# A change to a kernel

A Trainium2 kernel in raw Bass. Each change is traced through the code before it is run; then its result is given, and at the end why.

## The inputs

From the reference program:

~~~python
kernel_name = 'mk_gps_d4_gnn_r16_3df359'
~~~

The reference program's inputs, by name, type and shape:

~~~text
x: float32 [512, 768]
src: int32 [16384]
dst: int32 [16384]
L0_gnn_W1: float32 [768, 6144]
L0_gnn_a_src1: float32 [8, 768]
L0_gnn_a_dst1: float32 [8, 768]
L0_gnn_b1: float32 [6144]
L0_gnn_W2: float32 [6144, 768]
L0_gnn_a_src2: float32 [1, 768]
L0_gnn_a_dst2: float32 [1, 768]
L0_gnn_b2: float32 [768]
L0_mix_ln1_g: float32 [768]
L0_mix_ln1_b: float32 [768]
L0_mix_qkv_w: float32 [768, 2304]
L0_mix_qkv_b: float32 [2304]
L0_mix_w_orf: float32 [12, 64, 384]
L0_mix_proj_w: float32 [768, 768]
L0_mix_proj_b: float32 [768]
L0_mix_ln2_g: float32 [768]
L0_mix_ln2_b: float32 [768]
L0_mix_fc1_w: float32 [768, 3072]
L0_mix_fc1_b: float32 [3072]
L0_mix_fc2_w: float32 [3072, 768]
L0_mix_fc2_b: float32 [768]
L0_ffn_input_ids: int32 [1, 128]
L0_ffn_gate_w: float32 [768, 8]
L0_ffn_gate_bias: float32 [8]
L0_ffn_w1: float32 [8, 768, 192]
L0_ffn_w2: float32 [8, 192, 768]
L0_ffn_w3: float32 [8, 768, 192]
L0_ffn_w1s: float32 [768, 192]
L0_ffn_w2s: float32 [192, 768]
L0_ffn_w3s: float32 [768, 192]
L1_gnn_W1: float32 [768, 768]
L1_gnn_a_src1: float32 [8, 96]
L1_gnn_a_dst1: float32 [8, 96]
L1_gnn_b1: float32 [768]
L1_gnn_W2: float32 [768, 768]
L1_gnn_a_src2: float32 [1, 768]
L1_gnn_a_dst2: float32 [1, 768]
L1_gnn_b2: float32 [768]
L1_mix_ln_gamma: float32 [768]
L1_mix_ln_beta: float32 [768]
L1_mix_w_qkv: float32 [2304, 768]
L1_mix_w_proj: float32 [768, 768]
L1_mix_b_proj: float32 [768]
L1_ffn_fc1_w: float32 [192, 768]
L1_ffn_fc1_b: float32 [192]
L1_ffn_fc2_w: float32 [768, 192]
L1_ffn_fc2_b: float32 [768]
L1_ffn_gate_pair: float32 [6, 2, 768]
L1_ffn_atom_in_w: float32 [5, 192, 768]
L1_ffn_atom_in_b: float32 [5, 192]
L1_ffn_atom_out_w: float32 [5, 768, 192]
L1_ffn_atom_out_b: float32 [5, 768]
L1_ffn_balance_bias: float32 [6, 2]
L2_gnn_W: float32 [768, 768]
L2_gnn_b: float32 [768]
L2_mix_Wq: float32 [768, 768]
L2_mix_bq: float32 [768]
L2_mix_Wk: float32 [768, 768]
L2_mix_bk: float32 [768]
L2_mix_Wv: float32 [768, 768]
L2_mix_bv: float32 [768]
L2_mix_Wo: float32 [768, 768]
L2_mix_bo: float32 [768]
L2_ffn_shared_gate: float32 [768, 1536]
L2_ffn_shared_up: float32 [768, 1536]
L2_ffn_shared_down: float32 [1536, 768]
L2_ffn_routed_gate: float32 [3, 768, 1536]
L2_ffn_routed_up: float32 [3, 768, 1536]
L2_ffn_routed_down: float32 [3, 1536, 768]
L2_ffn_router_w: float32 [768, 3]
L2_ffn_routing_bias: float32 [3]
L3_gnn_W: float32 [768, 768]
L3_gnn_b: float32 [768]
L3_mix_qkv_w: float32 [768, 2304]
L3_mix_qkv_b: float32 [2304]
L3_mix_proj_w: float32 [768, 768]
L3_mix_proj_b: float32 [768]
L3_mix_fc1_w: float32 [768, 3072]
L3_mix_fc1_b: float32 [3072]
L3_mix_fc2_w: float32 [3072, 768]
L3_mix_fc2_b: float32 [768]
L3_mix_ln1_w: float32 [768]
L3_mix_ln1_b: float32 [768]
L3_mix_ln2_w: float32 [768]
L3_mix_ln2_b: float32 [768]
L3_ffn_router_w: float32 [768, 8]
L3_ffn_w1: float32 [8, 768, 192]
L3_ffn_b1: float32 [8, 192]
L3_ffn_w2: float32 [8, 192, 768]
L3_ffn_b2: float32 [8, 768]
~~~

## The kernel

This version passes the check below. Parts that the changes do not touch are left out, as marked.

~~~python
from contextlib import ExitStack, contextmanager
import concourse.bass as bass
import numpy as np
from concourse import mybir
F32 = mybir.dt.float32
F32R = mybir.dt.float32r
BF16 = mybir.dt.bfloat16
I32 = mybir.dt.int32
I16 = mybir.dt.int16
ALU = mybir.AluOpType
ACT = mybir.ActivationFunctionType
AX_X = mybir.AxisListType.X
P = 128
N = 512
D = 768
KC = D // P
NT = N // P
# ... lines 18 to 22 left out
GAT = 8
# ... lines 24 to 39 left out
COL = {}
# ... lines 41 to 49 left out
class Side:
# ... lines 51 to 53 left out
    def due(self, sem, k=1):
        n = self.seen[sem.name] = self.seen.get(sem.name, 0) + k
        return n if self.i is None else self.i * self.per.get(sem.name, 0) + n
    def coming(self, sem):
        n = self.seen.get(sem.name, 0) + 1
        return n if self.i is None else self.i * self.per.get(sem.name, 0) + n
    def step(self, ins):
        ins.then_inc(self.own, 1)
        self.eng.wait_ge(self.own, self.due(self.own))
    @contextmanager
    def loop(self, what, n):
        key = f"{what}/{self.name}"
        self.per = self.events.get(key, {})
        before, held = dict(self.seen), dict(self.pending)
# ... lines 68 to 120 left out
def build(nc, t, out, only=None, LOOP_EVENTS={}):
# ... lines 122 to 129 left out
    ctx = ExitStack()
    with ctx:
        def sb(name, shape, dt=F32, where=ctx):
            return where.enter_context(nc.sbuf_tensor(name, shape, dt))
        def sem(name):
            return ctx.enter_context(nc.semaphore(name))
        raw = sb("raw", [P, 2, 3, KC, P])
        w_hi = sb("w_hi", [P, 2, 3, KC, P], F32R)
        w_lo = sb("w_lo", [P, 2, 3, KC, P], F32R)
# ... lines 139 to 150 stand in the diff
        u_lo = sb("u_lo", [P, KC, 2 * GAT], F32R)
        ident_r = sb("ident_r", [P, P], F32R)
        row = sb("row", [P, N])
        rows = sb("rows", [P, 2, D])
# ... lines 155 to 159 left out
        counts = sb("counts", [P, NT, N], I16)
        no_edge = sb("no_edge", [P, NT, N], BF16)
        junk = sb("junk", [1, 16])
        ident = sb("ident", [P, P])
        ones = sb("ones", [P, P])
# ... lines 165 to 167 left out
        al = sb("al", [P, 2, NT, GAT])
        gat_v = sb("gat_v", [P, 4, NT, GAT])
        gat_r = sb("gat_r", [P, 2, NT, 8])
        gat_inv = sb("gat_inv", [P, 2, NT])
        with ExitStack() as s:
            e_hi = sb("e_hi", [P, NT, N], F32R, s)
            e_lo = sb("e_lo", [P, NT, N], F32R, s)
        with ExitStack() as s:
            edge_w = [sb(f"edge_w{u}", [P, NT, N], F32, s) for u in range(2)]
        with ExitStack() as s:
# ... lines 178 to 188 left out
        with ExitStack() as s:
            u_rows = sb("u_rows", [P, 2, 2, D], F32, s)
            w1_last = sb("w1_last", [P, D], F32, s)
        with ExitStack() as s:
            k_n = sb("k_n", [P, 2, NT, P], F32, s)
            v_n = sb("v_n", [P, 2, NT, P + 2], F32, s)
            q_t = sb("q_t", [P, 2, N], F32, s)
# ... lines 196 to 198 left out
        with ExitStack() as s:
            gate_s = sb("gate_s", [P, 12, NT, 8], F32, s)
            comb_n = sb("comb_n", [P, NT, 16], F32, s)
            with ExitStack() as s2:
                comb_t = sb("comb_t", [16, N], F32, s2)
                sel = sb("sel", [16, 3 * D], F32, s2)
                sel_now = sb("sel_now", [16, D], F32, s2)
            with ExitStack() as s2:
# ... lines 207 to 211 left out
        ps = ctx.enter_context(nc.psum_tensor("ps", [P, 8, N], F32))
        scr_n = scr[:, :, :].rearrange("p k n -> p (k n)").rearrange("p (m d) -> p m d", m=NT)
        hidden = exp_1[0]
# ... lines 215 to 231 stand in the diff
            n = W1_EARLY + slot + slot // 4
            return [m for m in ((n, n + 1) if slot % 4 == 3 else (n,)) if m < GAT * KC]
        def v_at(group, m):
            u = 4 * group + m
            v = w1_ring[:, :, :].rearrange("p a d -> p (a d)")[:, u * 396:u * 396 + 396] if u < 7 else scr[:, 2, 0:396]
            return v.rearrange("p (h c) -> p h c", h=6)
        head_n = [v[:, :, :].rearrange("p k n -> p (k n)")[:, 0:2 * GAT * C2].rearrange(
            "p (m h c) -> p m h c", m=2, h=GAT) for v in head_f]
        loaded, edges_in, rows_in, sel_in = (sem(n) for n in ("loaded", "edges_in", "rows_in", "sel_in"))
        orf_in = [sem(f"orf_in{b}") for b in range(2)]
        k2_made, q2_made = sem("k2_made"), sem("q2_made")
        setup_done = sem("setup_done")
        hot_made, hot_used = sem("hot_made"), sem("hot_used")
        pool_done = sem("pool_done")
        raw_in = [sem(f"raw_in{b}") for b in range(6)]
        w_high, w_split, w_used = sem("w_high"), sem("w_split"), sem("w_used")
        raw_used = sem("raw_used")
        tile_for = {"act": sem("tile_for_act"), "dve": sem("tile_for_dve")}
        bank_free = {r: [sem(f"bank_free_by_{r}{b}") for b in range(8)] for r in ("act", "dve")}
        act_to_dve, act_to_pe = sem("act_to_dve"), sem("act_to_pe")
        dve_to_act, dve_to_pe = sem("dve_to_act"), sem("dve_to_pe")
        rows_free, orf_free = sem("rows_free"), sem("orf_free")
        act_own, dve_own = sem("act_own"), sem("dve_own")
        stored = sem("stored")
        w1_in = [sem(f"w1_in{b}") for b in range(W1_RING)]
        u_rows_in = [sem(f"u_rows_in{b}") for b in range(2)]
        w1_free, u_high, u_split = sem("w1_free"), sem("u_high"), sem("u_split")
        nodes_made, diag_made = sem("nodes_made"), sem("diag_made")
        exps_made, e_raw, e_split = sem("exps_made"), sem("e_raw"), sem("e_split")
        logits_out, row_terms, row_sets = sem("logits_out"), sem("row_terms"), sem("row_sets")
        exps_merged, inv_made = sem("exps_merged"), sem("inv_made")
# ... lines 263 to 265 left out
        def _(sp):
# ... lines 267 to 272 left out
            for n, (first, count, whole, before) in enumerate(stretches):
# ... lines 274 to 277 left out
                freed, freed_turns = raw_used if whole else w_split, before + count
                with sp.Fori(1, count) as i:
                    for b in range(6):
                        sp.wait_ge(freed, i * 6 + (before * 6 + b - 5))
                        load(i + first, b)
        @block.gpsimd
        def _(pool):
# ... lines 285 to 288 left out
            pool.iota(iota[:, :], pattern=[[1, N]], base=0, channel_multiplier=0).then_inc(setup_done, 1)
            pool.memset(ones[:, :], 1.0).then_inc(setup_done, 1)
# ... lines 291 to 309 left out
        def _(pe):
# ... lines 311 to 316 left out
            def done(mm, b, reader):
                mm.then_inc(tile_for[reader], 1)
                S.pending[b] = reader
# ... lines 320 to 426 left out
            def norm(since=None):
# ... lines 428 to 437 left out
                for j in range(KC):
                    pe.wait_ge(act_to_pe, S.due(act_to_pe))
# ... lines 440 to 448 left out
            def first_norm(e):
# ... lines 450 to 457 left out
                if e % 2 == 0 and 0 <= j < KC:
                    if j == 0:
                        use(7)
                    pe.wait_ge(act_to_pe, S.due(act_to_pe))
# ... lines 462 to 503 left out
            def x_to_nodes(units):
                for u in units:
                    half, w = divmod(u, KC)
# ... lines 507 to 709 left out
            def experts(X, what, n, per_chunk):
                def expert(first):
                    turn_t(X, "act", normed, last=False)
                    if first:
                        combine_rows()
                    pe.wait_ge(dve_to_pe, S.due(dve_to_pe))
                    if not per_chunk:
                        use(6)
                        done(pe.matmul(ps[:, 6], sel_now[:, 0:P], comb_t[:, :], start=True, stop=True), 6, "dve")
                    for g in range(2):
                        for j in range(3):
                            blocks()
                            f = 3 * g + j
                            tile_t(f, g, j, X, "dve")
                            if per_chunk:
                                use(6)
                                done(pe.matmul(ps[:, 6], sel_now[:, f * P:f * P + P], comb_t[:, :], start=True, stop=True),
                                     6, "dve")
                            blocks_used(1, False)
                    turn_t(H, "dve", chunks_due())
                expert(True)
                with S.loop(what, n - 1):
                    expert(False)
# ... lines 733 to 770 left out
            def gat_logits():
                pe.wait_ge(u_split, S.due(u_split))
                use(6)
                for k in range(KC):
                    pe.wait_ge(dve_to_pe, plain[k])
                    mm = mm3(ps[0:2 * GAT, 6], u_hi[:, k], u_lo[:, k], A[0][:, k], A[1][:, k], k == 0, k == KC - 1)
# ... lines 777 to 782 left out
            def gat_source(h):
# ... lines 784 to 787 left out
                done(pe.matmul(ps[:, b], gat_sel[0:16, h], row[0:16, :], start=True, stop=True), b, "dve")
            def gat_targets(half, b):
                pe.wait_ge(row_terms, half + 1)
                use(b)
                for m in range(NT):
                    mm = pe.transpose(ps[0:8, b, m * P:m * P + P], gat_r[:, half, m], ident[:, :])
                done(mm, b, "dve")
            def gat_head_rows(h):
                pe.wait_ge(row_sets, h // 4 + 1)
                for r in range(2):
                    b = (6 if h % 2 else 2) + r
                    use(b)
                    if owed[0]:
# ... lines 801 to 813 stand in the diff
                            mm = mm3(ps[:, b, 0:384].rearrange("p (j c) -> p j c", j=3), A[0][:, k, c], A[1][:, k, c],
                                     w_hi[:, g, :, k], w_lo[:, g, :, k], k == 0, k == KC - 1)
# ... lines 816 to 818 left out
            def gat_product(h):
                b = h % 2
                use(b)
                for k in range(NT):
                    pe.wait_ge(dve_to_pe, S.due(dve_to_pe))
                for m in range(NT):
                    for k in range(NT):
                        mm = pe.matmul(ps[:, b, m * P:m * P + C2], e_one[h % 4](k)[:, m * P:m * P + P],
                                       head_n[k // 2][:, k % 2, h], start=k == 0, stop=k == NT - 1, skip_group_check=True)
                done(mm, b, "dve")
                S.pending[b] = "act"
# ... lines 830 to 897 left out
            if part("mix1"):
                since = linear_attention(B, "attention1")
                gat_logits()
                def beside_projection(f, half=False):
                    if (f, half) == (4, True):
                        gat_source(4)
                        gat_source(5)
                    if (f, half) == (5, True):
                        gat_targets(0, 1)
                    if (f, half) == (5, False):
                        gat_source(6)
                        gat_source(7)
                        gat_head_rows(0)
# ... lines 911 to 917 left out
                        gat_source(3)
                turn_t(H, "dve", since, last=False, behind_chunk=behind_chunk, after=beside_projection,
# ... lines 920 to 935 stand in the diff
                acc_n = acc[:, :, :].rearrange("p k n -> p (k n)").rearrange("p (m d) -> p m d", m=NT)
                transposes(lambda m, j: acc_n[:, m, j * P:j * P + P], "act")
# ... lines 938 to 942 left out
            if part("ffn1"):
# ... lines 944 to 950 left out
                def class_gates():
                    pe.wait_ge(dve_to_pe, S.due(dve_to_pe))
                    for k in range(KC):
                        mm = pe.matmul(ps[:, 6, 0:30], ones[:, :], aux[:, k % 4, (k // 4) * 32:(k // 4) * 32 + 30],
# ... lines 955 to 984 left out
                for f in range(KC):
                    use(f)
                    for k in range(2):
                        if f == 0:
                            pe.wait_ge(act_to_pe, S.due(act_to_pe))
# ... lines 990 to 1039 left out
            if part("ffn3"):
# ... lines 1041 to 1060 left out
                for n in range(3):
                    for f in range(KC):
                        q = 6 * n + f
                        whole_block(turn + n, f)
                        if q < 16:
                            use(f)
                            c = slice(64 * (q // 2), 64 * (q // 2) + 64)
                            for k in range(KC):
                                if q == 0:
                                    pe.wait_ge(act_to_pe, S.due(act_to_pe))
# ... lines 1071 to 1076 left out
                for n in range(3):
                    if n == 0:
                        pe.wait_ge(act_to_pe, S.due(act_to_pe))
# ... lines 1080 to 1098 left out
                pe.wait_ge(act_to_pe, S.due(act_to_pe))
# ... lines 1100 to 1103 left out
        def _(act):
# ... lines 1105 to 1107 left out
            def freed(ins, b):
                ins.then_inc(bank_free["act"][b], 1)
                act.wait_ge(bank_free["act"][b], S.due(bank_free["act"][b]))
            def mark(sem):
                marks[0] = (marks[0] + 1) % 7
                act.activation(junk[:, marks[0]:marks[0] + 1], ones[0:1, 0:1], ACT.Copy).then_inc(sem, 1)
# ... lines 1114 to 1126 left out
            def norm(src, dst, X, beta=None):
                for j in range(KC):
# ... lines 1129 to 1131 left out
                    act.activation(aux[:, j % 4], scr[:, j], ACT.Square).then_inc(act_to_pe, 1)
                act.wait_ge(dve_to_act, S.due(dve_to_act))
                act.activation(row[:, :], row[:, :], ACT.Sqrt).then_inc(act_to_dve, 1)
                if X:
                    for j in range(KC):
                        act.wait_ge(dve_to_act, S.due(dve_to_act))
                        bias = {"bias": col(beta, j)} if beta else {}
                        act.activation(X[0][:, j], dst[:, j], ACT.Identity, **bias).then_inc(act_to_dve, 1)
            def norm_twice(beta):
                for j in range(KC):
# ... lines 1142 to 1144 left out
                    act.activation(aux[:, j % 4], scr[:, j], ACT.Square).then_inc(act_to_pe, 1)
# ... lines 1146 to 1149 left out
                for j in range(KC):
                    act.wait_ge(dve_to_act, S.due(dve_to_act))
                    act.activation(B[0][:, j], acc[:, j], ACT.Identity, bias=col(beta, j)).then_inc(act_to_dve, 1)
# ... lines 1153 to 1165 left out
            def edge_weights():
                act.wait_ge(tile_for["act"], S.due(tile_for["act"], 2))
                for m in range(NT):
# ... lines 1169 to 1172 left out
                    e2 = act.activation(aux[:, q + 1], ps[:, 3], ACT.Exp, bias=nv[:, 3, m:m + 1])
                    if m < NT - 1:
                        e2.then_inc(act_to_dve, 1)
                    else:
                        freed(e2, 3)
# ... lines 1178 to 1180 left out
            def head_output(bias, from_psum=False):
                for s in range(KC + 1):
                    if s < KC:
# ... lines 1184 to 1190 left out
                        act.activation(aux[:, q], src, ACT.Exp, bias=bias(s))
                        r = act.activation(aux[:, q + 1], src, ACT.Relu, bias=bias(s))
# ... lines 1193 to 1197 left out
                    if s >= 1:
                        act.wait_ge(dve_to_act, S.due(dve_to_act))
                        act.activation(H[0][:, s - 1], scr[:, s - 1], ACT.Identity, bias=-1.0).then_inc(act_to_dve, 1)
# ... lines 1201 to 1207 stand in the diff
            def next_w1(used):
                for n in used:
                    if n + W1_RING < GAT * KC:
                        act.wait_ge(w1_free, n + 2)
                        load_w1(n + W1_RING)
                    if n % KC == KC - 1 and n // KC + 2 < GAT:
                        act.wait_ge(w1_free, n + 2)
                        load_u_rows(n // KC + 2)
            def first_w1():
                act.wait_ge(w1_free, 1)
# ... lines 1218 to 1224 left out
            def gelu_turn(i, slots=True):
                for j in range(KC):
                    if j == 3 and not slots:
                        act.wait_ge(w1_free, GAT * KC + 1)
                        act.copy(u_hi[:, :, :], u_all[:, :, :]).then_inc(u_high, 1)
                    act.wait_ge(tile_for["act"], S.due(tile_for["act"]))
                    S.step(act.activation(ps[:, j], ps[:, j], ACT.Gelu_apprx_tanh, bias=col("L0_mix_fc1_b", i * KC + j)))
# ... lines 1232 to 1234 left out
                if slots:
                    for j in range(KC):
# ... lines 1237 to 1255 stand in the diff
                freed(e2, b + 1)
                act.wait_ge(bank_free["act"][b], S.due(bank_free["act"][b]))
                mark(act_to_dve)
            def gat_scaled(h):
                accn = acc[:, :, :].rearrange("p k n -> p (k n)").rearrange("p (m d) -> p m d", m=NT)
                act.wait_ge(inv_made, h + 1)
                for m in range(NT):
                    ins = act.activation(accn[:, m, h * C1:h * C1 + C1], ps[:, h % 2, m * P:m * P + C1], ACT.Identity,
                                         scale=gat_inv[:, h % 2, m:m + 1])
                freed(ins, h % 2)
# ... lines 1266 to 1268 left out
            def head_weights(h):
                act.wait_ge(tile_for["act"], S.due(tile_for["act"], 2))
                for m in range(NT):
                    q = 2 * (m % 2)
                    e1 = act.activation(aux[:, q], ps[:, 6], ACT.Exp, bias=al[:, 0, m, h:h + 1])
                    if m == NT - 1:
                        freed(e1, 6)
                    e2 = act.activation(aux[:, q + 1], ps[:, 7], ACT.Exp, bias=nv[:, 3, m:m + 1])
                    if m < NT - 1:
                        e2.then_inc(exps_made, 1)
                    else:
                        freed(e2, 7)
# ... lines 1281 to 1287 left out
            def head_elu(h):
                for s in range(KC + 1):
                    if s < KC:
# ... lines 1291 to 1293 left out
                        act.activation(ps[:, s], ps[:, s], ACT.Relu, bias=b).then_inc(act_to_dve, 1)
                    if s >= 1:
                        act.wait_ge(dve_to_act, S.due(dve_to_act))
                        act.activation(H[0][:, s - 1], ps[:, s - 1], ACT.Identity, bias=-1.0).then_inc(act_to_dve, 1)
            def x_nodes():
                for u in range(2 * KC):
                    half, w = divmod(u, KC)
# ... lines 1301 to 1359 left out
            def experts(what, n):
                with S.loop(what, n) as i:
                    gated_high(KC)
# ... lines 1363 to 1368 left out
            def router_exp():
                act.wait_ge(dve_to_act, S.due(dve_to_act))
                act.activation(gate_s[:, 1], gate_s[:, 0], ACT.Exp).then_inc(act_to_dve, 1)
# ... lines 1372 to 1383 left out
            if "mix0" in parts:
# ... lines 1385 to 1397 left out
                for h in range(GAT):
                    head_elu(h)
                    if h + 1 < GAT:
                        aggregate_high()
                    if h + 2 < GAT:
# ... lines 1403 to 1409 left out
            if "ffn0" in parts:
                load_rows(ROW_L1)
# ... lines 1412 to 1417 stand in the diff
                S.step(act.activation(gate_s[:, 4], gate_s[:, 3], ACT.Ln))
                mark(act_to_dve)
# ... lines 1420 to 1428 stand in the diff
                gated_high(2)
            norm_twice("L1_mix_ln_beta")
            if "mix1" in parts:
                load_rows(ROW_KV1)
# ... lines 1433 to 1448 stand in the diff
                load_rows(ROW_L1B)
                act.wait_ge(dve_to_act, S.due(dve_to_act))
                features_n()
                edge_weights()
            if "ffn1" in parts:
# ... lines 1454 to 1461 left out
                act.activation(rt[:, 3, 0:6], rt[:, 2, 0:6], ACT.Exp).then_inc(act_to_dve, 1)
                act.activation(junk[:, 7:8], ones[0:1, 0:1], ACT.Gelu)
                for q in range(2):
                    act.wait_ge(tile_for["act"], S.due(tile_for["act"]))
                    freed(act.activation(scr[:, q], ps[:, q], ACT.Gelu, bias=col("L1_ffn_in_b", q)), q)
                    mark(act_to_pe)
# ... lines 1468 to 1480 left out
            if "ffn2" in parts:
                norm(x, acc, A)
                act.wait_ge(dve_to_act, S.due(dve_to_act))
                act.activation(gate_s[:, 2, :, 0:3], gate_s[:, 1, :, 0:3], ACT.Exp, scale=-1.0).then_inc(act_to_dve, 1)
# ... lines 1485 to 1496 left out
            if "ffn3" in parts:
# ... lines 1498 to 1507 left out
                act.activation(gate_s[:, 2], gate_s[:, 1], ACT.Exp).then_inc(act_to_dve, 1)
# ... lines 1509 to 1513 left out
                for q in range(16):
                    act.wait_ge(tile_for["act"], S.due(tile_for["act"]))
                    c, c0 = slice(q % 8 * 64, q % 8 * 64 + 64), 64 * (q // 2)
                    freed(act.activation(hidden[:, q // 8, c], ps[:, q % 6, c0:c0 + 64], ACT.Gelu_apprx_tanh,
                                         bias=col("L3_ffn_b1", q)), q % 6)
# ... lines 1519 to 1535 left out
        def _(dve):
# ... lines 1537 to 1540 left out
            def freed(ins, b):
                ins.then_inc(bank_free["dve"][b], 1)
                dve.wait_ge(bank_free["dve"][b], S.due(bank_free["dve"][b]))
            def mark(sem):
                marks[0] = (marks[0] + 1) % 7
                dve.memset(junk[:, 8 + marks[0]:9 + marks[0]], 0.0).then_inc(sem, 1)
# ... lines 1547 to 1549 left out
            def low(X, j, v, beta=None):
                dve.wait_ge(act_to_dve, S.due(act_to_dve))
                if beta:
                    dve.scalar_tensor_tensor(out=X[1][:, j], in0=v, scalar=col(beta, j), in1=X[0][:, j], op0=ALU.add,
                                             op1=ALU.subtract).then_inc(dve_to_pe, 1)
                    return
                dve.tensor_tensor(X[1][:, j], v, X[0][:, j], ALU.subtract).then_inc(dve_to_pe, 1)
# ... lines 1557 to 1676 left out
            def diagonals(v, block):
                dve.tensor_tensor(aux[:, :, block * P:block * P + P], ident[:, :].unsqueeze(1).to_broadcast([P, NT, P]),
                                  v.unsqueeze(2).to_broadcast([P, NT, P]), ALU.mult).then_inc(dve_to_pe, 1)
# ... lines 1680 to 1696 left out
            def edge_weights():
                def low_e(m):
                    dve.tensor_tensor(e_lo[:, m], scr[:, m], e_hi[:, m], ALU.subtract).then_inc(dve_to_pe, 1)
# ... lines 1700 to 1715 left out
            def head_output(from_psum=False):
                for s in range(KC + 2):
# ... lines 1718 to 1727 left out
                    if s >= 2:
                        j = s - 2
                        dve.wait_ge(act_to_dve, S.due(act_to_dve))
                        dve.scalar_tensor_tensor(out=H[1][:, j], in0=scr[:, j], scalar=-1.0, in1=H[0][:, j], op0=ALU.add,
                                                 op1=ALU.subtract).then_inc(dve_to_pe, 1)
            def attention_vectors(blocks):
                for n in blocks:
# ... lines 1735 to 1737 left out
                    dve.wait_ge(w1_in[n % W1_RING], (n // W1_RING + 1) * 16)
# ... lines 1739 to 1743 left out
                    ins.then_inc(w1_free, 1)
                    dve.wait_ge(w1_free, n + 2)
            def head_diag(v, block):
                dve.tensor_tensor(diag[:, :, block * P:block * P + P], ident[:, :].unsqueeze(1).to_broadcast([P, NT, P]),
                                  v.unsqueeze(2).to_broadcast([P, NT, P]), ALU.mult).then_inc(diag_made, 1)
# ... lines 1749 to 1766 left out
            def head_low(m):
                if m != NT - 2:
                    dve.wait_ge(exps_made, S.due(exps_made))
                dve.tensor_tensor(e_lo[:, m], scr[:, m], e_hi[:, m], ALU.subtract).then_inc(e_split, 1)
# ... lines 1771 to 1854 left out
            def performer():
# ... lines 1856 to 1885 left out
                def out_low(c):
                    dve.wait_ge(act_to_dve, S.due(act_to_dve))
                    dve.tensor_tensor(H[1][:, c], aux[:, 3], H[0][:, c], ALU.subtract).then_inc(dve_to_pe, 1)
# ... lines 1889 to 1918 left out
            def linear_attention(what, eps):
# ... lines 1920 to 1925 left out
                with S.loop(what, 3) as i:
# ... lines 1927 to 1958 left out
                    for g in range(2):
                        dve.wait_ge(act_to_dve, S.due(act_to_dve))
                        f = bass.ds(2 * i + g, 1)
                        dve.tensor_tensor(H[1][:, f].rearrange("p o n -> p (o n)"), aux[:, 2 + g],
                                          H[0][:, f].rearrange("p o n -> p (o n)"), ALU.subtract).then_inc(dve_to_pe, 1)
# ... lines 1964 to 1973 left out
            def experts(what, n, limit, per_chunk, beside=None):
                def expert(i):
                    dve.tensor_copy(sel_now[:, :], sel[:, bass.ds(i * D, D)]).then_inc(dve_to_pe, 1) if per_chunk else \
                        dve.tensor_copy(sel_now[:, 0:P], sel[:, bass.ds(i * P, P)]).then_inc(dve_to_pe, 1)
                    if not per_chunk:
                        dve.wait_ge(tile_for["dve"], S.due(tile_for["dve"]))
                        freed(dve.tensor_copy(row[:, :], ps[:, 6]), 6)
                    if beside:
                        beside(2 * i)
                    for j in range(KC):
                        if per_chunk:
                            clamped(j, j, limit)
                        else:
                            dve.wait_ge(tile_for["dve"], S.due(tile_for["dve"]))
                            freed(dve.tensor_tensor(scr[:, j], scr[:, j], ps[:, j], ALU.mult), j)
                            dve.tensor_tensor(scr[:, j], scr[:, j], row[:, :], ALU.mult).then_inc(dve_to_act, 1)
                        if j >= 1:
                            low(H, j - 1, scr[:, j - 1])
                    low(H, KC - 1, scr[:, KC - 1])
                    if beside:
                        beside(2 * i + 1)
                    add_t(x)
                if beside:
                    for i in range(n):
                        expert(i)
                else:
                    with S.loop(what, n) as i:
                        expert(i)
            def gat_vectors(blocks):
                for k in blocks:
                    if k == 0:
                        dve.wait_ge(rows_in, S.due(rows_in, 16))
# ... lines 2006 to 2012 stand in the diff
                            S.step(ins)
                    ins.then_inc(w1_free, 1)
                    dve.wait_ge(w1_free, GAT_W1 + 2 + k)
                if KC - 1 in blocks:
                    mark(rows_free)
            most, total, top, src_02 = (gat_v[:, n] for n in range(4))
# ... lines 2019 to 2034 left out
            def gat_terms(half):
                c = slice(4 * half, 4 * half + 4)
# ... lines 2037 to 2039 left out
                dve.tensor_tensor(gat_r[:, half, :, 0:4], al[:, 1, :, c], top[:, :, c], ALU.subtract)
                S.step(dve.scalar_tensor_tensor(out=gat_r[:, half, :, 4:8], in0=al[:, 1, :, c], scalar=0.2, in1=top[:, :, c],
                                                op0=ALU.mult, op1=ALU.subtract))
# ... lines 2043 to 2056 stand in the diff
                        dve.wait_ge(exps_merged, S.due(exps_merged))
                        dve.scalar_tensor_tensor(out=e, in0=e, scalar=1.0, in1=counts[:, m - 1], op0=ALU.min, op1=ALU.mult)\
                           .then_inc(dve_to_pe, 1)
            def gat_inverse(h):
                inv = gat_inv[:, h % 2]
                dve.wait_ge(tile_for["dve"], S.due(tile_for["dve"]))
                S.step(dve.tensor_scalar(inv, ps[:, h % 2, :].rearrange("p (m c) -> p m c", m=NT)[:, :, C1], 1e-16, None, ALU.add))
                dve.reciprocal(inv, inv).then_inc(inv_made, 1)
# ... lines 2065 to 2071 left out
            def best(src, eq, mask):
                S.step(dve.tensor_reduce(nv[:, 8], src, AX_X, ALU.max))
                S.step(dve.tensor_tensor(eq, src, nv[:, 8, :].unsqueeze(2).to_broadcast(list(src.shape)), ALU.is_equal))
                S.step(dve.scalar_tensor_tensor(out=eq, in0=eq, scalar=-100.0, in1=gate_s[:, 11, :, 0:src.shape[2]],
                                                op0=ALU.mult, op1=ALU.add))
                S.step(dve.tensor_reduce(nv[:, 8], eq, AX_X, ALU.min))
                S.step(dve.tensor_tensor(mask, eq,
                                         nv[:, 8, :].unsqueeze(2).to_broadcast(list(src.shape)), ALU.is_equal))
            def numbers():
                for e in range(8):
                    dve.memset(gate_s[:, 11, :, e:e + 1], float(e))
# ... lines 2083 to 2086 left out
            def router_logits(n):
                dve.wait_ge(tile_for["dve"], S.due(tile_for["dve"]))
                freed(dve.tensor_copy(row[0:n, :], ps[0:n, 6]), 6)
# ... lines 2090 to 2096 stand in the diff
                best(rank, tmp, mask)
                S.step(dve.tensor_tensor(two, two, mask, ALU.add))
                S.step(dve.tensor_tensor(two, two, score, ALU.mult))
                S.step(dve.tensor_reduce(nv[:, 9], two, AX_X, ALU.add))
                S.step(dve.tensor_scalar(nv[:, 9], nv[:, 9], 1e-6 if n == 8 else 0.0, None, ALU.max))
# ... lines 2102 to 2107 stand in the diff
            dve.wait_ge(edges_in, 32)
            dve.wait_ge(setup_done, n_setup)
            dve.tensor_copy(src_f[:, :], src_i[:, :])
# ... lines 2111 to 2126 left out
            if "mix0" in parts:
# ... lines 2128 to 2145 left out
                dve.tensor_tensor(u_lo[:, :, :], u_all[:, :, :], u_hi[:, :, :], ALU.subtract).then_inc(u_split, 1)
# ... lines 2147 to 2166 left out
                for h in range(GAT):
# ... lines 2168 to 2174 left out
                    for u in range(2 * NT):
# ... lines 2176 to 2180 left out
                        if h + 1 == GAT and u >= NT:
# ... lines 2182 to 2185 left out
                for m in range(NT):
                    dve.wait_ge(act_to_dve, S.due(act_to_dve))
                    dve.tensor_tensor(bn[1][:, m], accn[:, m], bn[0][:, m], ALU.subtract)
# ... lines 2189 to 2191 left out
            if "ffn0" in parts:
# ... lines 2193 to 2195 left out
                S.step(dve.tensor_scalar(gate_s[:, 1], gate_s[:, 0], -1.0, None, ALU.mult))
                dve.tensor_tensor(gate_s[:, 1], gate_s[:, 1], gate_s[:, 0], ALU.max).then_inc(dve_to_act, 1)
                dve.wait_ge(act_to_dve, S.due(act_to_dve))
                dve.tensor_scalar(gate_s[:, 3], gate_s[:, 2], 1.0, None, ALU.add).then_inc(dve_to_act, 1)
                dve.wait_ge(act_to_dve, S.due(act_to_dve))
                dve.scalar_tensor_tensor(out=gate_s[:, 5], in0=gate_s[:, 0], scalar=0.0, in1=gate_s[:, 4], op0=ALU.max,
                                         op1=ALU.add).then_inc(dve_to_act, 1)
                dve.wait_ge(act_to_dve, S.due(act_to_dve))
# ... lines 2204 to 2215 stand in the diff
                for j in range(2):
                    low(H, j, scr[:, j])
# ... lines 2218 to 2237 left out
            if "gnn1" in parts:
                gat_maxima(6)
                gat_maxima(7)
                gat_terms(1)
# ... lines 2242 to 2250 stand in the diff
                features_n(lambda m: terms(sn, m))
                source_row()
# ... lines 2253 to 2258 left out
            if "ffn1" in parts:
                norm(x, acc, None, 1e-5)
                g3 = small[:, :, GP:GP + 12]
                for k in range(KC):
                    o = aux[:, k % 4, (k // 4) * 32:(k // 4) * 32 + 30]
                    xk = acc[:, k, 0:NCLS]
                    dve.tensor_tensor(o[:, 0:12].rearrange("p (n r) -> p n r", r=2), g3[:, k].rearrange("p (n r) -> p n r", r=2),
                                      xk.unsqueeze(2).to_broadcast([P, NCLS, 2]), ALU.mult)
# ... lines 2267 to 2301 left out
                bias = COL["L1_ffn_in_b"] + 2
# ... lines 2303 to 2411 left out
def weight_stream(v, parts):
# ... lines 2413 to 2438 left out
    if "gnn0" in parts:
        w1, w2 = v["L0_gnn_W1"], v["L0_gnn_W2"]
# ... lines 2441 to 2509 left out
def lay_out(v, parts):
# ... lines 2511 to 2517 left out
    rows = np.zeros((NROWS, 2, D), np.float32)
    rows[0:8, 0], rows[0:8, 1] = v["L0_gnn_a_src1"], v["L0_gnn_a_dst1"]
    rows[ROW_L0B, 0], rows[ROW_L0B, 1] = v["L0_gnn_a_src2"][0], v["L0_gnn_a_dst2"][0]
    rows[ROW_L1, 0], rows[ROW_L1, 1] = v["L1_gnn_a_src1"].reshape(D), v["L1_gnn_a_dst1"].reshape(D)
    rows[ROW_L1B, 0], rows[ROW_L1B, 1] = v["L1_gnn_a_src2"][0], v["L1_gnn_a_dst2"][0]
    rows[ROW_KV0] = v["L0_mix_qkv_b"].reshape(3, D)[1:]
    rows[ROW_KV2, 0], rows[ROW_KV2, 1] = v["L2_mix_bk"], v["L2_mix_bv"]
    rows[ROW_KV3] = v["L3_mix_qkv_b"].reshape(3, D)[1:]
# ... lines 2526 to 2560 left out
~~~

## The check

Each version is built for the chip and then run in the instruction-level simulator with its race detector on. The run must end, and the outputs must be finite and agree with the reference within bounds. A version can fail by a data race, a semaphore race, a deadlock, NaN or inf, wrong values, a read of memory that it has not written, or a refusal by the build. The simulator fills memory that was never written with NaN and refuses most reads of bytes that still belong to an earlier tile.

## Change 1, to the kernel above

~~~diff
--- before.py
+++ after.py
@@ -139,12 +139,16 @@
         x = sb("x", [P, KC, N])
         acc = sb("acc", [P, KC, N])
         scr = sb("scr", [P, KC, N])
+        with ExitStack() as s:
+            aux_r = sb("aux_r", [P, 4, N], F32R, s)
         aux = sb("aux", [P, 4, N])
         with ExitStack() as s:
             A, B, H = ((sb(f"{n}_hi", [P, KC, N], F32R, s), sb(f"{n}_lo", [P, KC, N], F32R, s)) for n in "ABH")
         exp_02, head_f, exp_1 = ((sb(f"{n}_0", [P, KC, N]), sb(f"{n}_1", [P, KC, N])) for n in ("exp_02", "head_f", "exp_1"))
         with ExitStack() as s:
             x_n = sb("x_n", [P, NT, D], F32R, s)
+        with ExitStack() as s:
+            ring_r = sb("ring_r", [P, 4, D], F32R, s)
         w1_ring = sb("w1_ring", [P, 4, D])
         u_all = sb("u_all", [P, KC, 2 * GAT])
         u_hi = sb("u_hi", [P, KC, 2 * GAT], F32R)
@@ -215,17 +219,19 @@
         counts_f = exp_02[0]
         spread = w1_ring[:, :, :].rearrange("p a d -> p (a d)")[:, 0:NT * N].rearrange("p (m n) -> p m n", m=NT)
         elu_exp = exp_02[1]
+        gat_sel_r = ring_r[:, :, :].rearrange("p a d -> p (a d)")[:, NT * N:NT * N + GAT * P].rearrange("p (h c) -> p h c", h=GAT)
+        gat_set = aux_r[0:8, :, :]
         gat_sel = w1_ring[:, :, :].rearrange("p a d -> p (a d)")[:, NT * N:NT * N + GAT * P].rearrange("p (h c) -> p h c", h=GAT)
         e_one = [lambda m: edge_w[0][:, m], lambda m: exp_1[0][:, m], lambda m: exp_1[1][:, m], lambda m: spread[:, m]]
-        e_slope = [lambda m: edge_w[1][:, m], lambda m: exp_1[m // 2][:, 4 + m % 2], lambda m: exp_02[0][:, m],
-                   lambda m: exp_02[1][:, m]]
-        slope_of = [0, 1, 0, 1, 2, 3, 0, 1]
+        e_slope = [lambda m: edge_w[1][:, m], lambda m: exp_1[m // 2][:, 4 + m % 2]]
         GAT_W1 = GAT * KC
         x_n_lo = A[0][:, :, :].rearrange("p k n -> p (k n)").rearrange("p (m d) -> p m d", m=NT)
         diag = scr[:, 4:6].rearrange("p a n -> p (a n)").rearrange("p (m c) -> p m c", m=NT)
         def w1_slot(n):
             return w1_ring[:, n] if n < 4 else w1_last[:, :]
         W1_RING, W1_EARLY = 5, 4
+        def gat_w1(k):
+            return w1_ring[:, k] if k < 4 else head_f[k - 4][:, :, :].rearrange("p k n -> p (k n)")[:, 0:D]
         def w1_loads(slot):
             return len([n for n in range(GAT_W1) if n % W1_RING == slot])
         def w1_blocks_at(slot):
@@ -801,13 +807,14 @@
                         pe.matmul(ps[0:2, b, 0:2], ones_b[:, :], ones_b[:, :], start=True, stop=True,
                                   skip_group_check=True).then_inc(w_used, owed[0])
                         owed[0] = 0
-                    done(pe.matmul(ps[:, b], gat_sel[0:8, 4 * r + h % 4], aux[0:8, 2 + h // 4], start=True, stop=True), b, "act")
+                    pe.matmul(ps[:, b], gat_sel_r[0:8, 4 * r + h % 4], gat_set[:, 2 + h // 4], start=True, stop=False)
+                    done(pe.matmul(ps[:, b], gat_sel_r[0:8, 4 * r + h % 4], gat_set[:, h // 4], start=False, stop=True), b, "act")
             def gat_features(between):
                 for g in range(2):
                     blocks(3)
                     for m in range(NT):
                         t = 4 * g + m
-                        b = (0, 1, 4, 5)[t % 4]
+                        b = (0, 1, 4, 5, 4, 5, 4, 5)[t]
                         use(b)
                         c = slice(m * P, m * P + P)
                         for k in range(KC):
@@ -920,16 +927,21 @@
                        halfway=lambda f: beside_projection(f, True))
             if part("gnn1"):
                 def beside_features(t):
-                    if t == 1:
+                    if t == 0:
                         gat_targets(1, 4)
-                    if t in (1, 2):
-                        gat_head_rows(t)
+                    if t in (0, 1, 3):
+                        gat_head_rows((1, 2, None, 3)[t])
+                    if t == 5:
+                        pe.wait_ge(act_to_pe, S.due(act_to_pe))
+                    if t in (5, 6):
+                        gat_product(t - 5)
+                        gat_head_rows(t - 1)
                 gat_features(beside_features)
-                gat_head_rows(3)
-                pe.wait_ge(act_to_pe, S.due(act_to_pe))
-                for h in range(GAT):
+                for h in range(2, GAT):
+                    if h == 4:
+                        pe.wait_ge(act_to_pe, S.due(act_to_pe))
                     gat_product(h)
-                    if h + 4 < GAT:
+                    if h < 4:
                         gat_head_rows(h + 4)
                 unpend()
                 pe.wait_ge(act_to_pe, S.due(act_to_pe))
@@ -1201,7 +1213,7 @@
             def load_w1(n):
                 act.dma_start(w1_slot(n % W1_RING), t["w1"][n]).then_inc(w1_in[n % W1_RING], 16)
             def load_gat_w1(k):
-                act.dma_start(w1_ring[:, k % 4], t["w1"][GAT_W1 + k]).then_inc(w1_in[k % 4], 16)
+                act.dma_start(gat_w1(k), t["w1"][GAT_W1 + k]).then_inc(w1_in[k % 4], 16)
             def load_u_rows(h):
                 act.dma_start(u_rows[:, h % 2], t["rows"][bass.ds(h, 1)].rearrange("o a d -> (o a) d").partition_broadcast(P))\
                    .then_inc(u_rows_in[h % 2], 16)
@@ -1237,19 +1249,18 @@
                         next_w1(used_at(12 * i + KC + j - 1))
             def gat_feature(u):
                 g, m = divmod(u, NT)
-                b = (0, 1, 4, 5)[u % 4]
+                b = (0, 1, 4, 5, 4, 5, 4, 5)[u]
                 act.wait_ge(tile_for["act"], S.due(tile_for["act"]))
                 freed(act.copy(head_n[m // 2][:, m % 2, 4 * g:4 * g + 4, 0:C1],
                                ps[:, b, 0:384].rearrange("p (h c) -> p h c", h=4)), b)
             def gat_exps(h):
                 b = 6 if h % 2 else 2
-                before = [u for u in range(h) if slope_of[u] == slope_of[h]]
-                if before:
-                    act.wait_ge(exps_merged, NT * (before[-1] + 1))
+                if h >= 2:
+                    act.wait_ge(exps_merged, NT * (h - 1))
                 act.wait_ge(tile_for["act"], S.due(tile_for["act"], 2))
                 for m in range(NT):
                     e1 = act.activation(e_one[h % 4](m), ps[:, b], ACT.Exp, bias=al[:, 0, m, h:h + 1])
-                    e2 = act.activation(e_slope[slope_of[h]](m), ps[:, b + 1], ACT.Exp, bias=gat_v[:, 3, m, h:h + 1])
+                    e2 = act.activation(e_slope[h % 2](m), ps[:, b + 1], ACT.Exp, bias=gat_v[:, 3, m, h:h + 1])
                     if m < NT - 1:
                         e2.then_inc(act_to_dve, 1)
                 e1.then_inc(bank_free["act"][b], 1)
@@ -1412,6 +1423,8 @@
                 for k in range(4):
                     load_gat_w1(k)
                 norm(x, acc, A)
+                for k in range(4, KC):
+                    load_gat_w1(k)
                 act.wait_ge(dve_to_act, S.due(dve_to_act))
                 act.activation(gate_s[:, 2], gate_s[:, 1], ACT.Exp, scale=-1.0).then_inc(act_to_dve, 1)
                 act.wait_ge(dve_to_act, S.due(dve_to_act))
@@ -1420,9 +1433,6 @@
                 act.wait_ge(dve_to_act, S.due(dve_to_act))
                 act.activation(gate_s[:, 6], gate_s[:, 5], ACT.Sqrt).then_inc(act_to_dve, 1)
                 act.dma_start(sel[0:16, :], t["sel0"]).then_inc(sel_in, 16)
-                for k in range(4, KC):
-                    act.wait_ge(w1_free, GAT_W1 + k - 2)
-                    load_gat_w1(k)
                 experts("experts0", 2)
                 act.wait_ge(w1_free, GAT_W1 + 1 + KC)
                 act.copy(u_hi[:, :, :], u_all[:, :, :]).then_inc(u_high, 1)
@@ -1433,16 +1443,26 @@
                 linear_attention("attention1", "zero")
             if "gnn1" in parts:
                 gat_exps(0)
-                for u in range(2 * NT):
-                    gat_feature(u)
-                    if u in (1, 2):
-                        gat_exps(u)
+                gat_feature(0)
+                gat_exps(1)
+                gat_feature(1)
+                gat_exps(2)
+                gat_feature(2)
+                gat_feature(3)
                 mark(act_to_pe)
                 gat_exps(3)
-                for h in range(4, GAT):
-                    gat_exps(h)
-                    gat_scaled(h - 4)
-                for h in range(GAT - 4, GAT):
+                gat_feature(4)
+                gat_feature(5)
+                gat_exps(4)
+                gat_feature(6)
+                gat_scaled(0)
+                gat_exps(5)
+                gat_feature(7)
+                mark(act_to_pe)
+                for h in range(1, 3):
+                    gat_scaled(h)
+                    gat_exps(h + 5)
+                for h in range(3, GAT):
                     gat_scaled(h)
                 mark(act_to_pe)
                 head_output(lambda j: col("L1_gnn_b1", j), True)
@@ -2006,7 +2026,7 @@
                     dve.wait_ge(w1_in[k % 4], (w1_loads(k % 4) + k // 4 + 1) * 16)
                     for r in range(2):
                         product = flat[:, r * D:r * D + D]
-                        S.step(dve.tensor_tensor(product, w1_ring[:, k % 4], rows[:, r], ALU.mult))
+                        S.step(dve.tensor_tensor(product, gat_w1(k), rows[:, r], ALU.mult))
                         ins = dve.tensor_reduce(u_all[:, k, r * GAT:r * GAT + GAT], product.rearrange("p (h c) -> p h c", h=GAT),
                                                 AX_X, ALU.add)
                         if r == 0:
@@ -2043,14 +2063,15 @@
                 mark(row_terms)
             def gat_targets(half, b):
                 dve.wait_ge(tile_for["dve"], S.due(tile_for["dve"]))
-                freed(dve.tensor_copy(aux[0:8, 2 + half], ps[0:8, b]), b)
+                S.step(dve.tensor_copy(gat_set[:, 2 + half], ps[0:8, b]))
+                freed(dve.tensor_tensor(gat_set[:, half], ps[0:8, b], gat_set[:, 2 + half], ALU.subtract), b)
                 mark(row_sets)
             def gat_weights(h):
                 for m in range(NT + 1):
                     if m < NT:
                         e = e_one[h % 4](m)
                         dve.wait_ge(act_to_dve, S.due(act_to_dve))
-                        dve.scalar_tensor_tensor(out=e, in0=e, scalar=1.0, in1=e_slope[slope_of[h]](m), op0=ALU.min, op1=ALU.max)\
+                        dve.scalar_tensor_tensor(out=e, in0=e, scalar=1.0, in1=e_slope[h % 2](m), op0=ALU.min, op1=ALU.max)\
                            .then_inc(exps_merged, 1)
                     if m >= 1:
                         e = e_one[h % 4](m - 1)
@@ -2090,7 +2111,7 @@
                 mark(dve_to_pe)
                 dve.wait_ge(tile_for["dve"], S.due(tile_for["dve"]))
                 freed(dve.tensor_copy(gate_s[:, 0, :, 0:n], ps[:, 7, 0:32].rearrange("p (m e) -> p m e", m=NT)[:, :, 0:n]), 7)
-            def combine(n, score, rank):
+            def combine(n, score, rank, beside=None):
                 mask, two, tmp = gate_s[:, 7, :, 0:n], gate_s[:, 8, :, 0:n], gate_s[:, 9, :, 0:n]
                 best(rank, tmp, two)
                 S.step(dve.scalar_tensor_tensor(out=rank, in0=two, scalar=-3e38, in1=rank, op0=ALU.mult, op1=ALU.add))
@@ -2102,6 +2123,8 @@
                 S.step(dve.reciprocal(nv[:, 9], nv[:, 9]))
                 dve.tensor_tensor(comb_n[:, :, 0:n], two, nv[:, 9, :].unsqueeze(2).to_broadcast([P, NT, n]), ALU.mult)\
                    .then_inc(dve_to_pe, 1)
+                if beside:
+                    beside()
                 dve.wait_ge(tile_for["dve"], S.due(tile_for["dve"]))
                 freed(dve.tensor_copy(comb_t[:, :], ps[0:16, 6]), 6)
                 dve.wait_ge(sel_in, S.due(sel_in, 16))
@@ -2204,12 +2227,12 @@
                 for m in range(NT):
                     ins = dve.tensor_tensor(gate_s[:, 10, m], gate_s[:, 6, m], vecs[:, V_GATE:V_GATE + 8], ALU.add)
                 S.step(ins)
-                combine(8, gate_s[:, 6], gate_s[:, 10])
-                experts("experts0", 2, 10.0, True, lambda n: gat_vectors((range(4), range(4, KC))[n]) if n < 2 else None)
+                combine(8, gate_s[:, 6], gate_s[:, 10], lambda: gat_vectors(range(3)))
+                experts("experts0", 2, 10.0, True, lambda n: gat_vectors(range(3, KC)) if n == 1 else None)
                 dve.tensor_copy(sel_now[:, 0:2 * P], sel[:, 2 * D:2 * D + 2 * P]).then_inc(dve_to_pe, 1)
                 dve.wait_ge(u_high, S.due(u_high))
                 dve.tensor_tensor(u_lo[:, :, :], u_all[:, :, :], u_hi[:, :, :], ALU.subtract).then_inc(u_split, 1)
-                S.step(dve.tensor_tensor(gat_sel[0:16], ones[0:16, :].unsqueeze(1).to_broadcast([16, GAT, P]),
+                S.step(dve.tensor_tensor(gat_sel_r[0:16], ones[0:16, :].unsqueeze(1).to_broadcast([16, GAT, P]),
                                          ident[0:16, 0:GAT].unsqueeze(2).to_broadcast([16, GAT, P]), ALU.mult))
                 for j in range(2):
                     clamped(j, j, 10.0)
@@ -2242,9 +2265,9 @@
                 gat_targets(1, 4)
                 for h in range(GAT):
                     gat_weights(h)
-                    if h >= 2:
-                        gat_inverse(h - 2)
-                for h in range(GAT - 2, GAT):
+                    if h >= 3:
+                        gat_inverse(h - 3)
+                for h in range(GAT - 3, GAT):
                     gat_inverse(h)
                 head_output(True)
                 mark(dve_to_act)
~~~

### Trace

1. The hunks, in order.
 - Allocation: `aux_r` (F32R) over the bytes of `aux`, and `ring_r` over those of `w1_ring`.
 - Views: `gat_sel_r`, `gat_set`; `e_slope` falls from four slots to two; `gat_w1(k)` puts k = 4, 5 in `head_f[0]`, `head_f[1]`.
 - PE `gat_head_rows`: two F32R matmuls, high then low. Feature banks become (0,1,4,5,4,5,4,5).
 - PE `beside_features`: products 0 and 1 and head rows 4 and 5 move among the features; two `act_to_pe` waits.
 - ACT `load_gat_w1`: destination `gat_w1(k)`, semaphore still `w1_in[k % 4]`. `gat_exps`: new `exps_merged` wait and slope index.
 - ACT ffn0: loads 4 and 5 move to just after `norm(x, acc, A)`; their `w1_free` waits go.
 - ACT gnn1: new order and a second mark.
 - DVE: `gat_vectors` reads `gat_w1(k)`; `gat_targets` splits into high and low; `combine` takes `beside`; `gat_vectors` splits 3/3; `gat_sel_r` is written; the inverse lags by three heads.

2. Aliases. Each `with ExitStack()` closes before `aux` or `w1_ring` is allocated at the same size, so the views share bytes. `gat_sel_r` starts at column 4·512 = 2048 and holds 8·128 = 1024 columns, ending at 3072 = 4·768. DVE writes it as F32R with ones and zeros; `gat_source` still reads those bytes as `gat_sel`. 0 and 1 survive rounding.

3. Does the high/low split read before it is written? `S.step(dve.tensor_copy(gat_set[:, 2 + half], ps[0:8, b]))` waits for its own completion, then the subtract takes one PSUM and one SBUF input, which is legal. `freed` waits, then `mark(row_sets)`. PE waits `row_sets >= h // 4 + 1` and reads slots 2 + h//4 and h//4, the pair just written. The matmuls run start=True, stop=False, then start=False, stop=True in one bank. Other users of `aux` slots 0 and 1 in the attention's tail are left out.

4. Do the ACT tiles still pair up? PE's releases to "act" after head rows 0 run F0, HR1, F1, HR2, F2, F3, HR3, F4, F5, HR4, F6, HR5, F7, HR6, HR7. ACT takes exps 0, F0, exps 1, F1, exps 2, F2, F3, exps 3, F4, F5, exps 4, F6, scaled 0, exps 5, F7, scaled 1, exps 6, scaled 2, exps 7. The sequences agree.

5. Does the new order deadlock? Product 0 needs the first mark (after F3) and weights 0. HR4 needs banks 2 and 3 from exps 2. F6 needs bank 4 from F4. Scaled 0 needs `inv_made` 1, which DVE gives after weights 3; that needs exps 3, earlier on ACT. Product 2 needs bank 0 from scaled 0. Product 3 needs scaled 1, whose inverse follows weights 4, fed by exps 4. HR7 follows product 3, and exps 7 follows scaled 2, whose inverse follows weights 5. Product 4 waits for the second mark, set after F7. Three `act_to_pe` marks meet three PE waits. No cycle appears.

6. Are the exponential slots reused too early? Exps h waits for `exps_merged` 4·(h−1): 4 for h = 2, 12 for h = 4, 24 for h = 7, which is when weights h−2 have read slope h%2. `e_one[h % 4]` for h = 4 is rewritten after HR4, which PE issues after product 0; the Trainium skill page on TensorE says matmuls complete in program order. `exp_02`, which aliases A, is not written while features still read A. Each reuse has a closing line.

7. Do loads 4 and 5 overwrite live bytes? `head_f` overlays B_hi and B_lo. ACT issues them after `norm`, whose last waits depend on PE's statistics, so earlier PE reads of B precede them. `norm_twice` writes B after ACT has waited `w1_free` at GAT_W1 + 1 + KC, by which time all six blocks are consumed. The destinations are safe.

8. What of their semaphores? The removed block was `act.wait_ge(w1_free, GAT_W1 + k - 2)` before `load_gat_w1(k)`. For k = 4 it held the load until DVE had consumed block 0, hence until DVE had passed its wait on `w1_in[0]`. The new code issues k = 0..3, runs `norm(x, acc, A)`, then issues k = 4 and 5. k = 4 increments `w1_in[0]` and k = 5 increments `w1_in[1]`, the semaphores of k = 0 and k = 1.

9. Does anything between order load 0's completion before load 4's issue? The norm lines wait on `dve_to_act` and `tile_for["act"]` only. DVE's first wait for block 0 is in `gat_vectors(range(3))`, now called inside `combine`, after router logits that need A from that norm and after ACT's `gate_s` activations, which follow loads 4 and 5 in ACT's program. So no wait on `w1_in[0]` separates the two.

10. Values. With L = `w1_loads(0)` earlier loads, DVE waits `w1_in[0] >= (L + 1) * 16` for k = 0 and (L + 2)·16 for k = 4. Loads 0 and 4 may both be in flight, each adding 16 in parts. Twelve parts of load 0 and four of load 4 meet the first wait while load 0 is not fully landed. The Trainium skill page on DMA describes exactly this for two DMAs sharing one semaphore, and says completion is not FIFO per issuing engine. The distance in time across the norm makes it unlikely to bite, but it is no order. `w1_in[1]` with k = 1 and k = 5 has the same fault; k = 2 and 3 are alone.

11. Remaining: `combine`'s `beside` runs before its tile wait and needs only `rows_in` and `w1_in`, so it cannot block PE. The scratch `flat` is defined in lines left out.

12. Weighing: tile order and slot reuse close. The shared `w1_in[0]` and `w1_in[1]` do not: two unordered DMAs can meet one wait, in every schedule as the code stands. The forecast is that the race detector reports a semaphore race on the W1 loads; any stale read would be the same fault seen as data.

Verdict before the run: it fails with a semaphore race (chance of passing: 10 in 100).

### Result

The version failed with a semaphore race.

~~~text
SemaphoreRace: DVE (I-19083) waits for semaphore $149 w1_in0 >= 176, which can be met by Activation (I-15303) (incremented it to 176) and also by Activation (I-15335) (incremented it to 192): on hardware the wait may pass after either.
~~~

## Why change 1 failed

Another version passed the same check. Against the failing version (the hunks that bear on the fault; 4 others are left out):

~~~diff
--- before.py
+++ after.py
@@ -261,6 +258,7 @@
         stored = sem("stored")
         w1_in = [sem(f"w1_in{b}") for b in range(W1_RING)]
         u_rows_in = [sem(f"u_rows_in{b}") for b in range(2)]
+        gat_w1_in = [sem(f"gat_w1_in{b}") for b in range(2)]
         w1_free, u_high, u_split = sem("w1_free"), sem("u_high"), sem("u_split")
         nodes_made, diag_made = sem("nodes_made"), sem("diag_made")
         exps_made, e_raw, e_split = sem("exps_made"), sem("e_raw"), sem("e_split")
@@ -1213,7 +1211,8 @@
             def load_w1(n):
                 act.dma_start(w1_slot(n % W1_RING), t["w1"][n]).then_inc(w1_in[n % W1_RING], 16)
             def load_gat_w1(k):
-                act.dma_start(gat_w1(k), t["w1"][GAT_W1 + k]).then_inc(w1_in[k % 4], 16)
+                act.dma_start(gat_w1(k), t["w1"][GAT_W1 + k])\
+                   .then_inc(w1_in[k] if k < 4 else gat_w1_in[k - 4], 16)
             def load_u_rows(h):
                 act.dma_start(u_rows[:, h % 2], t["rows"][bass.ds(h, 1)].rearrange("o a d -> (o a) d").partition_broadcast(P))\
                    .then_inc(u_rows_in[h % 2], 16)
@@ -2023,7 +2022,7 @@
                 for k in blocks:
                     if k == 0:
                         dve.wait_ge(rows_in, S.due(rows_in, 16))
-                    dve.wait_ge(w1_in[k % 4], (w1_loads(k % 4) + k // 4 + 1) * 16)
+                    dve.wait_ge(w1_in[k] if k < 4 else gat_w1_in[k - 4], (w1_loads(k) + 1) * 16 if k < 4 else 16)
                     for r in range(2):
                         product = flat[:, r * D:r * D + D]
                         S.step(dve.tensor_tensor(product, gat_w1(k), rows[:, r], ALU.mult))
~~~

The fault is one semaphore shared by two W1 loads that nothing orders. `load_gat_w1(k)` increments `w1_in[k % 4]`, so k = 0 and k = 4 both raise `w1_in0`.

`w1_loads(0)` counts n = 0, 5, …, 45, which is 10. DVE's wait for block 0 is therefore (10 + 0 + 1)·16 = 176, and for block 4 it is 192; both figures are in the message. The two Activation instructions are likely loads 0 and 4.

The passing kernel had `act.wait_ge(w1_free, GAT_W1 + k - 2)` before loads 4 and 5. For k = 4 that is GAT_W1 + 2, reached once DVE had passed its 176 wait and consumed block 0. The change removes it and issues load 4 right after `norm(x, acc, A)`, before DVE reaches block 0. Loads 1 and 5 share `w1_in1` likewise, also at 176, but the message does not name them.

The repair adds `gat_w1_in`, increments `gat_w1_in[k - 4]` for k = 4 and 5, and waits for 16 there. 176 becomes the last value of `w1_in0`, a cure rather than silencing.

The deciding rule comes from the message. The DMA skill page says the same sharing can do harm on a chip: two in-flight DMAs on one semaphore can fill the count before the first has landed, and stale reads were seen on trn2. This kernel was not run on a chip.

The trace in hindsight. The forecast was right. Steps 8 to 10 decided it: the lost `w1_free` wait, the shared index, and the waits for (L + 1)·16 and (L + 2)·16, where L = 10 gives 176 and 192 as the message prints.

Step 9's account of what the norm lines wait on goes beyond the print, since the start of norm's loop is left out. Step 7's claim that earlier reads of B precede the loads, and step 3 on other users of `aux` slots 0 and 1, also rest on left-out lines.

The printed hunks of the passing version still load and read through `gat_w1(k)`. Four hunks are left out, and the line offsets show three fewer lines before `gat_w1_in`, so whether it keeps the two-slot `e_slope`, the new tile order and the `gat_set` split is not shown. The message names no second fault; the sharing of `w1_in[1]`, which the trace found, is cured in the passing version too.

To carry over. When a DMA load is issued earlier and a wait before it is deleted, check whether that wait also kept two loads on one semaphore apart, not just whether the destination bytes are free. A load that a wait does not count, and that can be in flight beside one it counts, needs its own semaphore, or an order after that wait or after the loads it counts.
